# A change to a kernel

A Trainium2 kernel in Tile. Each change is traced through the code before it is run; then its result is given, and at the end why.

## The inputs

From the reference program:

~~~python
kernel_name = 'mk_recurrent_d1_jaxref_r4_19e06c'
def setup_inputs(seed: int=0):
    np.random.seed(seed)
    _w = jnp.asarray
    def _L0_attn_setup():
        import jax, jax.numpy as jnp
        import numpy as np
        EMBED_DIM = 256
        NUM_HEADS = 16
        CONTEXT = 250
        MAX_PERIOD = 10000.0
        HEAD_DIM = EMBED_DIM // NUM_HEADS
        def _apply_rope(q, k):
            B, H, T, D = q.shape
            ds = jnp.arange(D // 2, dtype=jnp.float32)
            freqs = jnp.exp(ds * (-np.log(MAX_PERIOD) * 2.0 / D))
            ts = jnp.arange(T, dtype=jnp.float32)
            ang = ts[:, None] * freqs[None, :]
            cos = jnp.cos(ang)
            sin = jnp.sin(ang)
            def rot(x):
                xr = x.reshape(B, H, T, D // 2, 2)
                xa, xb = (xr[..., 0], xr[..., 1])
                ya = xa * cos - xb * sin
                yb = xa * sin + xb * cos
                return jnp.stack([ya, yb], axis=-1).reshape(B, H, T, D)
            return (rot(q), rot(k))
        key = jax.random.key(seed)
        k1, k2, k3 = jax.random.split(key, 3)
        B, T = (2, 512)
        query = jax.random.normal(k1, (B, T, EMBED_DIM), jnp.float32)
        in_proj_w = jax.random.normal(k2, (3 * EMBED_DIM, EMBED_DIM), jnp.float32) * EMBED_DIM ** (-0.5)
        out_proj_w = jax.random.normal(k3, (EMBED_DIM, EMBED_DIM), jnp.float32) * EMBED_DIM ** (-0.5)
        return {'query': query, 'in_proj_w': in_proj_w, 'out_proj_w': out_proj_w}
    _L0_attn_in = _L0_attn_setup()
    def _L0_ffn_setup():
        import jax, jax.numpy as jnp
        import numpy as np
        import math
        D_IN = 256
        FEATURES = (1024, 1024, 256)
        BATCH, SEQ = (8, 512)
        def _conn_dense(kernel_bool, x):
            w = jnp.where(kernel_bool, jnp.float32(1.0), jnp.float32(-1.0))
            return x @ w
        key = jax.random.key(seed)
        kx, kk0, kk1, kk2 = jax.random.split(key, 4)
        x = jax.random.normal(kx, (BATCH, SEQ, D_IN), dtype=jnp.float32)
        k0 = jax.random.randint(kk0, (2 * D_IN, FEATURES[0]), 0, 2).astype(jnp.bool_)
        k1 = jax.random.randint(kk1, (FEATURES[0], FEATURES[1]), 0, 2).astype(jnp.bool_)
        k2 = jax.random.randint(kk2, (FEATURES[1], FEATURES[2]), 0, 2).astype(jnp.bool_)
        s0 = jnp.asarray(1.0 / math.sqrt(2 * D_IN), dtype=jnp.float32)
        s1 = jnp.asarray(1.0 / math.sqrt(FEATURES[0]), dtype=jnp.float32)
        s2 = jnp.asarray(1.0 / math.sqrt(FEATURES[1]), dtype=jnp.float32)
        return {'x': x, 'k0': k0, 'k1': k1, 'k2': k2, 's0': s0, 's1': s1, 's2': s2}
    _L0_ffn_in = _L0_ffn_setup()
    _d = {'L0_attn_query': _L0_attn_in['query'], 'L0_attn_in_proj_w': _L0_attn_in['in_proj_w'], 'L0_attn_out_proj_w': _L0_attn_in['out_proj_w'], 'L0_ffn_k0': _L0_ffn_in['k0'], 'L0_ffn_k1': _L0_ffn_in['k1'], 'L0_ffn_k2': _L0_ffn_in['k2'], 'L0_ffn_s0': _L0_ffn_in['s0'], 'L0_ffn_s1': _L0_ffn_in['s1'], 'L0_ffn_s2': _L0_ffn_in['s2']}
    _x0 = _d['L0_attn_query']
    _d['L0_attn_query'] = jax.random.normal(jax.random.fold_in(jax.random.key(seed), 1), (8, 512, 256), dtype=_x0.dtype)
    del _x0
    return _d
~~~

## The kernel

This version passes the check below. Parts that the changes do not touch are left out, as marked.

~~~python
import heapq
import itertools
from contextlib import ExitStack
import concourse.bass as bass
import concourse.tile as tile
from concourse import mybir
from concourse.bass import ds, ts
from concourse.masks import make_identity
from concourse._compat import with_exitstack
F32 = mybir.dt.float32
F32R = mybir.dt.float32r
F16 = mybir.dt.float16
U8 = mybir.dt.uint8
AF = mybir.ActivationFunctionType
ALU = mybir.AluOpType
HEADS = 16
CONTEXT = 250
MAX_PERIOD = 10000.0
EPS = 1e-5
MASKED = -1e30
LEAST, MOST = 1e-20, 1e30
LEAST_VAR = 1e-11
# ... lines 23 to 37 left out
):
    nc = tc.nc
    P = 128
    B, T, E = x.shape
    H = HEADS
    D = E // H
    NT = T // P
    EC = E // P
    F0, F1 = k0.shape[1], k1.shape[1]
    NF0, NF1 = F0 // P, F1 // P
    SEEN = (CONTEXT + P) // 2 * 2
    WIN = 3 * P
    NG = H // 4
    assert CONTEXT <= 2 * P and D == 16 and EC == 2 and NT == 4 and NG == 4
    const = ctx.enter_context(tc.tile_pool(name="const", bufs=1))
    xpool = ctx.enter_context(tc.tile_pool(name="xpool", bufs=1))
    one = ctx.enter_context(tc.tile_pool(name="one", bufs=1))
    stacks = ctx.enter_context(tc.tile_pool(name="stacks", bufs=2))
    turned = ctx.enter_context(tc.tile_pool(name="turned", bufs=1))
    work = ctx.enter_context(tc.tile_pool(name="work", bufs=2))
    small = ctx.enter_context(tc.tile_pool(name="small", bufs=4))
    hpool = ctx.enter_context(tc.tile_pool(name="hpool", bufs=1))
    probs = ctx.enter_context(tc.tile_pool(name="probs", bufs=2))
    dram = ctx.enter_context(tc.tile_pool(name="dram", bufs=2, space=bass.MemoryType.DRAM))
    PSUM = bass.MemoryType.PSUM
    ps_s = ctx.enter_context(tc.tile_pool(name="ps_s", bufs=2, space=PSUM))
    ps_o = ctx.enter_context(tc.tile_pool(name="ps_o", bufs=1, space=PSUM))
    ps_m = ctx.enter_context(tc.tile_pool(name="ps_m", bufs=3, space=PSUM))
    xs = {}
    def load_x(b, t):
        xs[b, t] = xpool.tile([P, E], F32, tag=f"x{t}", name=f"x_{b}_{t}")
        queue = nc.scalar if b == 0 and t >= NT // 2 else nc.sync
        queue.dma_start(xs[b, t], x[b, ts(t, P), :])
    raw = ctx.enter_context(ExitStack())
    raw_pool = raw.enter_context(tc.tile_pool(name="raw", bufs=1))
    s_sb = const.tile([P, 5], F32, name="s_sb")
    first_half, second_half = s_sb[:, 3:4], s_sb[:, 4:5]
    wqkv_sb = const.tile([P, EC, 3 * E], F32, name="wqkv_sb")
    wo_sb = const.tile([P, EC, E], F32, name="wo_sb")
    rope_sb = const.tile([P, 2, T], F32, name="rope_sb")
    kb0 = raw_pool.tile([P, 2 * EC, F0], U8, name="kb0")
    kb1 = raw_pool.tile([P, NF0, F1], U8, name="kb1")
    kb2 = raw_pool.tile([P, NF1, E], U8, name="kb2")
    for t in range(NT):
        load_x(0, t)
    nc.scalar.dma_start(s_sb, s)
    for n in (1, 0, 2):
        nc.scalar.dma_start(
            wqkv_sb[:, :, ts(n, E)], w_qkv[:, ts(n, E)].rearrange("(c p) f -> p c f", p=P)
        )
    nc.sync.dma_start(kb0, k0.rearrange("(c p) f -> p c f", p=P))
    nc.sync.dma_start(rope_sb, rope.rearrange("i p t -> p i t"))
    nc.scalar.dma_start(kb1, k1.rearrange("(c p) f -> p c f", p=P))
    nc.sync.dma_start(kb2, k2.rearrange("(c p) f -> p c f", p=P))
    nc.sync.dma_start(wo_sb, w_o.rearrange("(c p) f -> p c f", p=P))
    ident = const.tile([P, P], F32, name="ident")
    make_identity(nc, ident)
    ones = const.tile([P, NT], F32, name="ones")
    nc.gpsimd.memset(ones, 1.0)
    minus_half = const.tile([P, NT], F32, name="minus_half")
    nc.gpsimd.memset(minus_half, -0.5)
    v_pad = const.tile([P, NT, H // 2, 3, D], F32, name="v_pad")
    nc.gpsimd.memset(v_pad, 1.0)
    counts = const.tile([P, 3 * B], F32, name="counts")
    w0, w1, w2 = (
        {
            p: const.tile(shape, dt, name=f"w{i}{p}_sb")
            for p, dt in (("h", F16), ("l", F32R))
        }
        for i, shape in enumerate(([P, EC, F0], [P, NF0, F1], [P, NF1, E]))
    )
    sgn = const.tile([P, 3], F32, name="sgn")
    sgnx = const.tile([P, 1], F32, name="sgnx")
    sgn2 = const.tile([P, 3], F32, name="sgn2")
    sgnn = const.tile([P, 3], F32, name="sgnn")
    scales = const.tile([P, 2], F32, name="scales")
    def signs():
        nc.vector.tensor_scalar(sgn2, s_sb[:, 0:3], 0.0, None, ALU.is_gt)
        nc.vector.tensor_scalar(sgnn, s_sb[:, 0:3], 0.0, None, ALU.is_lt)
        nc.vector.tensor_tensor(sgn, sgn2, sgnn, ALU.subtract)
        nc.vector.tensor_scalar(sgnx, sgn[:, 0:1], X_SCALE, None, ALU.mult)
        nc.vector.tensor_scalar(sgn2, sgn, 2.0 * W1_SCALE, None, ALU.mult)
        nc.vector.tensor_scalar(sgnn, sgn, -W1_SCALE, None, ALU.mult)
    def make_w0h(c):
        nc.vector.tensor_tensor(w0["h"][:, c], kb0[:, c], kb0[:, EC + c], ALU.subtract)
    def make_w0l(c):
        nc.scalar.copy(w0["l"][:, c], w0["h"][:, c])
    def make_w1(f, p, engine):
        w, k = w1[p][:, :, ts(f, P)], kb1[:, :, ts(f, P)]
        if engine is nc.scalar:
            nc.scalar.activation(w, k, AF.Identity, bias=sgnn[:, 1:2], scale=sgn2[:, 1:2])
        else:
            engine.tensor_scalar(w, k, sgn2[:, 1:2], sgnn[:, 1:2], ALU.mult, ALU.add)
    def make_w2():
        for p in "hl":
            nc.gpsimd.tensor_scalar(w2[p], kb2, 2.0, -1.0, ALU.mult, ALU.add)
        mag = small.tile([P, 3], F32, tag="mag", name="mag")
        nc.vector.tensor_tensor(mag, s_sb[:, 0:3], sgn, ALU.mult)
        nc.vector.tensor_scalar(
            mag[:, 0:1], mag[:, 0:1], 8.0 / (X_SCALE * W1_SCALE), mag[:, 1:2],
            ALU.mult, ALU.mult,
        )
        nc.vector.tensor_tensor(scales[:, 0:1], mag[:, 0:1], s_sb[:, 2:3], ALU.mult)
        nc.vector.tensor_scalar(scales[:, 1:2], scales[:, 0:1], -1.0, None, ALU.mult)
    SEQ = 42.0
    L1, L2, L3 = 0.87, 3.45, 1.87
    states = {}
    quick = set()
    def warm(count_):
        pw = ps_o.tile([P, P], F32, tag="po", name="warm")
        for n in range(count_):
            nc.tensor.matmul(pw, ident, ident, start=(n == 0), stop=(n == count_ - 1))
    def run(pieces):
        clock, count_, due = 0.0, itertools.count(), []
        def follow(at, more):
            for delay, f in more if isinstance(more, list) else ():
                heapq.heappush(due, (at + delay, next(count_), f))
        for _, cost, f in sorted(pieces, key=lambda piece: piece[0]):
            while due and due[0][0] <= clock:
                at, _, g = heapq.heappop(due)
                follow(at, g())
# ... lines 159 to 161 left out
        while due:
            at, _, g = heapq.heappop(due)
            follow(at, g())
    def stats(b):
        st = states[b] = {}
        n = 2 if b == 0 else NT
        mv = small.tile([P, NT, 2], F32, tag="mv", name=f"mv_{b}")
        rstd = small.tile([P, NT], F32, tag="rstd", name=f"rstd_{b}")
        st["mv"], st["rstd"] = mv, rstd
        for t in range(NT):
            bn = small.tile([P, 6], F32, tag="bn", name=f"bn_{b}_{t}")
            nc.vector.bn_stats(bn, xs[b, t])
            nc.vector.bn_aggr(mv[:, t, :], bn)
            if (t + 1) % n == 0:
                part = rstd[:, t + 1 - n : t + 1]
                nc.vector.tensor_scalar(part, mv[:, t + 1 - n : t + 1, 1], EPS, None, ALU.add)
                nc.gpsimd.tensor_tensor(part, part, minus_half[:, :n], ALU.pow)
        if b > 0:
            enough(b)
    def enough(b):
        mv = states[b]["mv"]
        nc.vector.scalar_tensor_tensor(
            mv[:, :, 1], mv[:, :, 1], LEAST_VAR, ones, ALU.is_ge, ALU.mult,
            accum_out=counts[:, 2 * B + b : 2 * B + b + 1],
        )
    def norm(b, t):
        st = states[b]
        xn = st["xn", t] = work.tile([P, E], F32, tag="xn", name=f"xn_{b}_{t}")
        nc.vector.tensor_scalar(
            xn, xs[b, t], st["mv"][:, t, 0:1], st["rstd"][:, t : t + 1],
            ALU.subtract, ALU.mult,
        )
    def turn_x(b, t, plain=False):
        st = states[b]
        xn = st.pop(("xn", t))
        if t == 0:
            st["xT"] = one.tile([P, EC, T], F32, tag="xT", name=f"xT_{b}")
            if plain:
                st["xp"] = one.tile([P, EC, T], F32, tag="xl", name=f"xp_{b}")
            else:
                for p, dt in (("h", F16), ("l", F32R)):
                    st["x" + p] = one.tile([P, EC, T], dt, tag="x" + p, name=f"x{p}_{b}")
        if b == 0 and not plain and t < 2:
            pt = ps_s.tile([P, 2, T], F32, tag="sc", name=f"xnT_ps_{b}_{t}")
            pt = pt[:, 0, : EC * P].rearrange("p (c q) -> p c q", c=EC)
        else:
            pt = ps_m.tile([P, EC, P], F32, tag="mm", name=f"xnT_ps_{b}_{t}")
        for c in range(EC):
            nc.tensor.transpose(pt[:, c, :], xn[:, ts(c, P)], ident)
        if plain:
            nc.vector.tensor_copy(st["xT"][:, :, ts(t, P)], pt)
            nc.scalar.mul(st["xp"][:, :, ts(t, P)], pt, sgnx)
            return
        hi, lo = (st["x" + p][:, :, ts(t, P)] for p in "hl")
        xT = st["xT"][:, :, ts(t, P)]
        def high():
            nc.scalar.mul(hi, pt, sgnx)
        def parts_():
            nc.vector.tensor_copy(xT, pt)
            high()
        def low():
            nc.vector.scalar_tensor_tensor(lo, pt, sgnx, hi, ALU.mult, ALU.subtract)
        if b == 0:
            nc.scalar.copy(xT, pt)
            st["parts", t] = [high, low]
            if t + 1 == NT:
                first_parts(2, 3)
            return
        return [(0.0, parts_), (0.5, low)]
    def first_parts(*tiles):
        for t in tiles:
            for f in states[0].pop(("parts", t)):
                f()
    def project_v(b, t):
        st = states[b]
        v = ps_m.tile([P, H // 2, 2, D], F32, tag="mm", name=f"v_ps_{b}_{t}")
        for c in range(EC):
            nc.tensor.matmul(
                v.rearrange("p n s d -> p (n s d)"),
                st["xT"][:, c, ts(t, P)],
                wqkv_sb[:, c, 2 * E :],
                start=(c == 0),
                stop=(c == EC - 1),
            )
        return [(0.0, lambda: nc.scalar.copy(v_pad[:, t, :, 0:3:2, :], v))]
    def project(b, what, part):
        st = states[b]
        col = E * "qk".index(what) + P * "ab".index(part)
        if b == 0 and what == "q":
            ps = ps_s.tile([P, 2, T], F32, tag="sc", name=f"{what}{part}_ps_{b}")[:, 0]
        else:
            ps = ps_m.tile([P, T], F32, tag="mm", name=f"{what}{part}_ps_{b}")
        for c in range(EC):
            nc.tensor.matmul(
                ps, wqkv_sb[:, c, ds(col, P)], st["xT"][:, c, :],
                start=(c == 0), stop=(c == EC - 1),
            )
        m = turned.tile(
            [P, 2, T], F32, tag=f"m{part}", name=f"m_{what}{part}_{b}",
            bufs=2 if part == "a" else 1,
        )
        st[what, part] = m
        hi_after, lo_after = (4.0, 5.1) if b else (7, 8.2) if what == "k" else (6, 7.2)
        def times(i):
            nc.vector.tensor_tensor(
                m[:, i], ps, rope_sb[:, i if part == "a" else 1 - i], ALU.mult
            )
        def both():
            times(0)
            times(1)
            if part == "b":
                return [
                    (1.4, lambda: rotate(b, what)),
                    (hi_after, lambda: split_hi(b, what)),
                    (lo_after, lambda: split_lo(b, what)),
                ]
        return [(1.5 if b == 0 and what + part == "qb" else 0.0, both)]
    def rotate(b, what):
        st = states[b]
        m, n = st[what, "a"], st.pop((what, "b"))
        for i, op in enumerate((ALU.subtract, ALU.add)):
            nc.gpsimd.tensor_tensor(m[:, i], m[:, i], n[:, i], op)
    def to_dram(b, what, part, tile_):
        st = states[b]
        for turn in range(2 if what == "q" else 1):
            if part == 0:
                st["dram", what, turn] = dram.tile(
                    [P, 4, T], F32, tag=f"{what}{turn}", name=f"d{what}{turn}_{b}"
                )
            nc.sync.dma_start(
                st["dram", what, turn][:, ds(2 * (part ^ turn), 2), :], tile_.bitcast(F32)
            )
    def split_hi(b, what):
        st = states[b]
        hi = st["hi"] = turned.tile([P, 2, T], F32R, tag="hi", name=f"{what}h_{b}")
        nc.scalar.copy(hi, st[what, "a"])
        to_dram(b, what, 0, hi)
    def split_lo(b, what):
        st = states[b]
        m = st.pop((what, "a"))
        lo = m.bitcast(F32R)
        nc.vector.tensor_tensor(lo, m, st["hi"].bitcast(F32), ALU.subtract)
        to_dram(b, what, 1, lo)
    def stack(b, g):
        st = states[b]
        for what in ("k0", "q0", "q1"):
            t = stacks.tile([P, T], F32R, tag=what, name=f"{what}_{b}_{g}")
            rows = st["dram", what[0], int(what[1])][32 * g : 32 * g + 32]
            nc.sync.dma_start(t.bitcast(F32), rows.rearrange("p n t -> (p n) t"))
            st[what, g] = t
    def prepare(b, plain=False):
        if b == 0:
            at = dict(stats=-40, norm=-38, x=-36, k=0, q=3, v=9.2)
            dx, dp, dv = 1.0, 1.5, 1.5
        else:
            at = dict(stats=9 if b > 1 else 12, norm=14.5, x=16.5, k=22, q=25, v=SEQ + 0.6)
            dx, dp, dv = 1.5, 1.5, 1.0
            at = {n: SEQ * (b - 1) + f for n, f in at.items()}
        out = [(at["stats"], 0, lambda: stats(b))]
        for t in range(NT):
            out += [
                (at["norm"] + dx * t, 0, lambda t=t: norm(b, t)),
                (at["x"] + dx * t, 0.25, lambda t=t: turn_x(b, t, plain)),
                (at["v"] + dv * t, 0.87, lambda t=t: project_v(b, t)),
            ]
        for what in "kq":
            out += [
                (at[what], 1.75, lambda w=what: project(b, w, "a")),
                (at[what] + dp, 1.75, lambda w=what: project(b, w, "b")),
            ]
        return out
    def layer(b, name, src, w, f, part=0, parts_=1, cols=slice(0, T)):
        st = states[b]
        nc_in = w["l"].shape[1]
        if f == 0 and part == 0 and cols.start == 0:
            for p, dt in (("h", F16), ("l", F32R)):
                st[name + p] = hpool.tile(
                    [P, NF0, T], dt, tag=f"{name}{p}", name=f"{name}{p}_{b}"
                )
        if part == 0:
            st["h"] = ps_m.tile([P, T], F32, tag="mm", name=f"h_ps_{b}_{f}")
        ph = st["h"][:, cols]
        of_both = [(p, c) for p in "hl" for c in range(nc_in)]
        n = len(of_both)
        for k in range(n * part // parts_, n * (part + 1) // parts_):
            p, c = of_both[k]
            nc.tensor.matmul(
                ph, w[p][:, c, ts(f, P)], st[src + p][:, c, cols],
                start=(k == 0), stop=(k == n - 1),
            )
        if part + 1 < parts_:
            return
        hi, lo = (st[name + p][:, f, cols] for p in "hl")
        def low():
            nc.vector.scalar_tensor_tensor(lo, ph, 0.0, hi, ALU.max, ALU.subtract)
        high = lambda: nc.scalar.activation(hi, ph, AF.Relu)
        return [(0.0, high), (0.6 if f + 1 < NF0 else 0.0, low)]
    def outputs(b):
        n = 1 if b + 1 < B else 2
        return [(f, ts(half, T // n)) for half in range(n) for f in range(EC)]
    def beside(b, u, tag):
        st = states[b]
        if b + 1 == B and u % 2:
            return st[tag][:, T // 2 :]
        if b + 1 == B and u == 2 and tag == "xr":
            st[tag] = turned.tile([P, 2, T], F32, tag="mb", name=f"xr_{b}_{u}", bufs=1)[:, 0]
        else:
            st[tag] = work.tile([P, T], F32, tag=tag, name=f"{tag}_{b}_{u}", bufs=1)
        return st[tag][:, : T // 2] if b + 1 == B else st[tag]
    def residual(b, u):
        f, cols = outputs(b)[u]
        xr = states[b]["xr", u] = beside(b, u, "xr")
        nc.sync.dma_start(xr, x_t[b, ts(f, P), cols])
    def last(b, u, how):
        st = states[b]
        f, cols = outputs(b)[u]
        if how == "final":
            pz = ps_s.tile([P, 2, T], F32, tag="sc", name=f"z_ps_{b}_{u}")[:, 0, : T // 2]
        else:
            pz = ps_m.tile([P, T], F32, tag="mm", name=f"z_ps_{b}_{u}")
            if b + 1 == B:
                pz = pz[:, : T // 2]
        if how == "at once":
            for c in range(NF1):
                nc.tensor.matmul(
                    pz, w2["l"][:, c, ts(f, P)].bitcast(F32), st["h2p"][:, c, cols],
                    start=(c == 0), stop=(c == NF1 - 1),
                )
# ... lines 390 to 396 left out
        if cols.start == 0:
            st["gate of", f] = outs.tile([P, T], F32, tag=f"gate{f}", name=f"gate_{b}_{f}")
# ... lines 399 to 402 left out
            def ends():
                nc.scalar.activation(den, pz, AF.Exp, scale=scales[:, 1:2])
                nc.scalar.activation(den, den, AF.Identity, bias=1.0)
                return [(0.0 if u == 2 else 0.88, ready)]
            def ready():
                nc.vector.reciprocal(den, den)
                nc.vector.scalar_tensor_tensor(
                    gate, pz, scales[:, 0:1], den, ALU.mult, ALU.mult
                )
            return [(0.0, ends)]
        def scale():
            nc.vector.tensor_scalar(gate, pz, scales[:, 0:1], None, ALU.mult)
            if how != "later":
                return [(7.5 if u == 0 else 11.0, lambda: gate_ready(b, u))]
        return [(0.0, scale)]
    def plain_ffn(b):
        st = states[b]
        for name, src, w in (("h1p", "xp", w0["l"]), ("h2p", "h1p", w1["l"])):
            h = st[name] = hpool.tile(
# ... lines 422 to 424 left out
            for f in range(NF0):
                ps = ps_m.tile([P, T], F32, tag="mm", name=f"f_h_{b}_{f}")
# ... lines 427 to 432 left out
    def gate_ready(b, u):
        st = states[b]
# ... lines 435 to 437 left out
        width = T // 2 if b + 1 == B else T
        def add():
            nc.gpsimd.tensor_scalar(den, den, 1.0, None, ALU.add)
            return [(0.9 + 1.1 * k, lambda k=k: invert_(k)) for k in range(2)]
        def invert_(k):
            part = den[:, ts(k, width // 2)]
            nc.vector.reciprocal(part, part)
            if k == 1:
                return [(1.8, lambda: nc.gpsimd.tensor_tensor(gate, gate, den, ALU.mult))]
        return [(0.5, add)]
    HALF = NF1 * L2 / 2 + 2 * L3
    def last_at(b, u):
        if b + 1 < B:
            return SEQ * (b + 1) + 4 * L1 * (u + 1) + 2 * L3 * u
        return SEQ * b + NF0 * L1 + NT * L3 + HALF * (u // 2 + 1) - 2 * L3 + L3 * (u % 2)
    def late(b, u):
        if b + 1 == B:
            return last_at(b, 3) + L3 + 0.9 * u
        return SEQ * (b + 1) + (33.5 + 6.4 * u if b + 2 < B else 19.2 + 5.0 * u)
    def finish_ffn(b, u, how):
        quick.add(last_at(b, u))
        out = [(last_at(b, u), L3 * (2 if b + 1 < B else 1), lambda: last(b, u, how))]
        if how == "later":
            out.append((late(b, u) - 4.5, 0, lambda: gate_ready(b, u)))
        return out
# ... lines 463 to 507 left out
    used = [[n for n, step_ in enumerate(steps) if g in {x[0] for x in step_}] for g in range(NG)]
    pending = []
    def once(f):
        calls = [f]
        return lambda: calls.pop()() if calls else None
    def scores(b, i):
        st = states[b]
        sc = [
            ps_s.tile([P, 2, T], F32, tag="sc", name=f"sc_{b}_{i}_{half}")
# ... lines 517 to 519 left out
        for g, j, first, n in steps[i]:
# ... lines 521 to 533 left out
    def exponentials(b, i, sc, n):
        p = probs.tile([P, 4, T], F32, tag="p", name=f"p_{b}_{i}")
        def exps():
            half_of(0)
            return [(0.3, second)]
        def half_of(half):
            nc.scalar.activation(
                p[:, 2 * half : 2 * half + 2, :n], sc[half][:, :, :n], AF.Exp,
                scale=D ** -0.5,
            )
# ... lines 544 to 548 left out
        for g, j, first, n in steps[i]:
# ... lines 550 to 564 left out
    def v_columns(j, g, r):
        of_pair = v_pad[:, j, 4 * (g // 2) + r].rearrange("p three d -> p (three d)")
        return of_pair[:, ds(D * (g % 2), 2 * D)]
    over = []
    def values(b, i, p):
        st = states[b]
        blocks, off = [], 0
        for g, j, first, n in steps[i]:
# ... lines 573 to 579 left out
        if now[0][1:3] == (0, 0):
            st["po"] = ps_o.tile([P, T], F32, tag="po", name=f"po_{b}_{g}")
            st["group"] = g
        po = st["po"]
        done = i >= used[g][-1]
        for k, (_, j, first, n, p_, off) in enumerate(now):
            for r in range(4):
                nc.tensor.matmul(
                    po[32 * r : 32 * r + 32, ds(j * P + first, n)],
                    v_columns(j, g, r),
                    p_[:, r, ds(off, n)],
                    start=(j == 0),
                    stop=(done and k == len(now) - 1),
                    skip_group_check=True,
                )
        if done:
            return [(0.0, lambda: keep(b, g, po))]
    def keep(b, g, po):
        st = states[b]
        if g % 2 == 0:
            for name, rows in (("V", first_half), ("S", second_half)):
                tile_ = st["half", name] = outs.tile(
                    [P, T], F32, tag=f"{name}{g // 2}", name=f"{name}_{b}_{g}",
                    bufs=2 if name == "V" else 1,
                )
                nc.scalar.mul(tile_, po, rows)
        else:
            for name, rows in (("V", second_half), ("S", first_half)):
                tile_ = st[name, g // 2] = st.pop(("half", name))
                nc.vector.scalar_tensor_tensor(tile_, po, rows, tile_, ALU.mult, ALU.add)
    def flush():
        if pending:
            *before, of_step = pending.pop()
            for f in before:
                f()
            return values(*of_step)
    def step(b, i):
        sc, n = scores(b, i)
        had = len(pending)
        more = flush() or []
        p, masks, exps = exponentials(b, i, sc, n)
        pending.append((exps, masks, (b, i, p)))
        return [(-0.7 if had else 0.0, exps)] + more
    def attention(b, among):
        first, end = SEQ * b + (20.6 if b == 0 else 0.0), ends_at(b)
        inside = sorted((at, cost) for at, cost, _ in among if first <= at < end)
        whole = sum(cost for _, cost in inside)
        times, done = [], 0.0
        places = {}
        for at, cost in inside:
            if at in quick or b == 0:
                places[at] = done
            done += cost
        for n in range(len(steps)):
            at = min(places, key=lambda at: abs(places[at] * len(steps) - whole * n))
            del places[at]
            times.append(at - 0.01)
        out = []
        for n in range(len(steps)):
            out.append((times[n], 1.7, lambda n=n: step(b, n)))
        for g in range(NG):
            at = times[used[g - 2][-1]] + 0.01 if g > 1 else first - (10.0 if b else 2.0)
            if b and g == 1:
                at = first + 0.01
            out.append((at, 0, lambda g=g: stack(b, g)))
        if b + 1 == B:
            out.append((end, 0.7, flush))
        return out
    def ends_at(b):
        return SEQ * b + (30.0 if b + 1 == B else SEQ)
    def invert(b, pair, n):
        part = states[b]["S", pair][:, ts(n, T // 4)]
        nc.vector.reciprocal(part, part)
    def divide(b, pair):
        st = states[b]
        V, S = st["V", pair], st["S", pair]
        R = turned.tile([P, 2, T], F32, tag="hi", name=f"R_{b}_{pair}")[:, 0]
        nc.vector.stream_shuffle(R, S, [(n + D) % 32 for n in range(32)])
        def product():
            nc.gpsimd.tensor_tensor(V, V, R, ALU.mult)
            return [(3.0 if b + 1 < B else 0.0, below)]
        def below():
            nc.gpsimd.tensor_scalar(R, S, 1 / MOST, None, ALU.is_ge)
            return [(4.0 if b + 1 < B else 1.5, count)]
        def count():
            n = 2 * b + pair
            nc.vector.scalar_tensor_tensor(
                R, S, 1 / LEAST, R, ALU.is_le, ALU.mult, accum_out=counts[:, n : n + 1]
            )
        return [(2.0, product)]
    def project_o(b, u, final=False):
        st = states[b]
        f, cols = outputs(b)[u]
        xr = st["xr", u]
        pp = ps_m.tile([P, T], F32, tag="mm", name=f"att_ps_{b}_{u}")
        if b + 1 == B:
            pp = pp[:, : T // 2]
        for c in range(EC):
            nc.tensor.matmul(
                pp, wo_sb[:, c, ts(f, P)], st["V", c][:, cols],
                start=(c == 0), stop=(c == EC - 1),
            )
        if final and u in (1, 2):
            if u == 1:
                st["att"] = turned.tile([P, 2, T], F32, tag="ma", name=f"att_{b}", bufs=2)
            att = st["att"][:, u - 1, : T // 2]
            def out_of_psum():
                y = st["gate", u]
                nc.scalar.copy(att, pp)
                nc.gpsimd.tensor_tensor(y, y, att, ALU.mult)
                adder = nc.vector if u == 1 else nc.gpsimd
                adder.tensor_tensor(y, y, xr, ALU.add)
                nc.sync.dma_start(out_t[b, ts(f, P), cols], y)
            return [(0.0, out_of_psum)]
        def product():
            y = st["gate", u]
            nc.vector.tensor_tensor(y, pp, y, ALU.mult)
            return [(0.0 if final else 0.5, store)]
        def store():
            y = st.pop(("gate", u))
            very_last = final and u + 1 == len(outputs(b))
            adder, queue = (nc.vector, nc.scalar) if very_last else (nc.gpsimd, nc.sync)
            adder.tensor_tensor(y, y, xr, ALU.add)
            queue.dma_start(out_t[b, ts(f, P), cols], y)
        return [(0.0, product)]
    def finish(b, final=False):
        out = []
        for u in range(len(outputs(b))):
            out.append((
                late(b, u), 1.75 if b + 1 < B else 0.87,
                lambda u=u: project_o(b, u, final),
            ))
        return out
    def divisions(b):
        out = []
        for pair in range(2):
            if b + 1 < B:
                first, d = (SEQ * b + 30.0, 2.0) if pair == 0 else (SEQ * (b + 1) + 4.2, 2.0)
            else:
                first, d = SEQ * b + (20.0 if pair == 0 else 30.6), 1.3
            for n in range(4):
                out.append((first + d * n, 0, lambda p=pair, n=n: invert(b, p, n)))
            out.append((first + d * 4, 0, lambda p=pair: divide(b, p)))
        return out
    whole = small.tile([1, 1], mybir.dt.int32, tag="whole", name="whole")
    def add_up():
        total = ps_m.tile([1, 3 * B], F32, tag="mm", name="total")
        nc.tensor.matmul(total, ones[:, 0:1], counts, start=True, stop=True)
        found_f = small.tile([1, 1], F32, tag="found", name="found_f")
        nc.vector.tensor_reduce(found_f, total, mybir.AxisListType.X, ALU.add)
        nc.vector.tensor_copy(whole, found_f)
    outs = None
    def swap():
        nonlocal outs
        raw.close()
        outs = ctx.enter_context(tc.tile_pool(name="outs", bufs=1))
    everything = [
        (-34.6, 0, signs), (-40.5, 0, lambda: warm(9)), (-34.7, 0, lambda: warm(2)),
        (-32.5, 0, lambda: warm(1)), (-31.0, 0, lambda: enough(0)),
        (-32.7, 0, lambda: first_parts(0, 1)),
        (19.2, 0, make_w2), (22.5, 0, swap), (SEQ * (B - 1) + 45.0, 0, add_up),
    ]
    for c in range(EC):
        everything += [
            (-34.4 if c == 0 else -32.8, 0, lambda c=c: make_w0h(c)),
            (-32.9 if c == 0 else -32.6, 0, lambda c=c: make_w0l(c)),
        ]
    for w, f, at, engine in (
        ("l", 0, -20, nc.gpsimd), ("l", 1, -19, nc.gpsimd), ("l", 2, 5.1, nc.gpsimd),
        ("h", 0, -17, nc.scalar), ("h", 1, -16, nc.scalar), ("h", 2, 5.2, nc.gpsimd),
        ("l", 3, 11.8, nc.gpsimd), ("l", 4, 11.9, nc.gpsimd), ("l", 5, 12.0, nc.gpsimd),
        ("l", 6, 19.3, nc.gpsimd), ("l", 7, 19.4, nc.gpsimd), ("h", 3, 15.2, nc.scalar),
        ("h", 4, 17.0, nc.scalar), ("h", 5, 18.7, nc.scalar), ("h", 6, 20.4, nc.scalar),
        ("h", 7, 22.2, nc.scalar),
    ):
        everything.append((at, 0, lambda f=f, w=w, e=engine: make_w1(f, w, e)))
    for b in range(B):
        everything += prepare(b) + ffn(b)
        for u in range(len(outputs(b))):
            how = "later" if b + 1 < B else "soon" if u < 2 else "final"
            everything += finish_ffn(b, u, how)
        for t in range(NT):
            if b + 1 < B:
                at = SEQ * b + 1.5 if b else 2.0
                everything.append((at + t, 0, lambda b=b, t=t: load_x(b + 1, t)))
        everything += divisions(b) + finish(b, b + 1 == B)
    for b in range(B):
        everything += attention(b, everything)
    ET = mybir.EngineType
# ... lines 769 to 772 left out
    def shifted(b, g, t, r, po):
        st = states[b]
        row = slice(32 * r, 32 * r + 32)
        j0 = max(0, t - 2)
        n = (t + 1 - j0) * P
        h = 4 * g + r
        sc = ps_s.tile([P, 2, T], F32, tag="sc", name=f"f_sc_{b}_{t}_{h}")
        for turn in range(2):
            nc.tensor.matmul(
                sc[:, 0, :n],
                st[f"q{turn}", g][row, ts(t, P)],
                st["k0", g][row, ds(j0 * P, n)],
                start=(turn == 0),
                stop=(turn == 1),
            )
        p = probs.tile([P, 4, WIN], F32, tag="p", name=f"f_p_{b}_{t}_{h}")
        x_, e, eT = p[:, 0, :n], p[:, 1, :n], p[:, 2, :]
        nc.scalar.copy(x_, sc[:, 0, :n])
        off = (t - j0) * P
        nc.gpsimd.affine_select(
            out=x_, in_=x_, compare_op=ALU.is_ge, fill=MASKED,
            base=off, pattern=[[-1, n]], channel_multiplier=1,
        )
        nc.gpsimd.affine_select(
            out=x_, in_=x_, compare_op=ALU.is_ge, fill=MASKED,
            base=CONTEXT - 1 - off, pattern=[[1, n]], channel_multiplier=-1,
        )
        top = small.tile([P, 1], F32, tag="top", name=f"f_top_{b}_{t}_{h}")
# ... lines 801 to 803 left out
        pt = ps_s.tile([P, 2, T], F32, tag="sc", name=f"f_pt_{b}_{t}_{h}")
# ... lines 805 to 815 left out
    with tc.If(found < n_rows):
        for b in range(B):
# ... lines 818 to 823 left out
            for g in range(NG):
                stack(b, g)
                po = ps_o.tile([P, T], F32, tag="po", name=f"f_po_{b}_{g}")
# ... lines 827 to 832 left out
def _rope(t, d):
    import numpy as np
    i = np.arange(d // 2, dtype=np.float32)
    freqs = np.exp(i * np.float32(-np.log(MAX_PERIOD) * 2.0 / d)).astype(np.float32)
    ang = np.arange(t, dtype=np.float32)[:, None] * freqs[None, :]
    both = np.stack([np.cos(ang).T, np.sin(ang).T])
    return np.tile(both, (1, HEADS, 1)).astype(np.float32)
def kernel(**inputs):
# ... lines 841 to 845 left out
    B, T, E = x.shape
    D = E // HEADS
# ... lines 848 to 851 left out
    s = np.tile(np.array(scales + [0, 0], np.float32), (128, 1))
# ... lines 853 to 869 left out
    for name, a in laid_out.items():
        a = np.ascontiguousarray(a)
        arrays[f"in_{name}_dram"] = a
        args.append(
            nc.dram_tensor(
# ... lines 875 to 877 left out
    args.append(nc.dram_tensor("out_dram", (B, E, T), F32, kind="ExternalOutput").ap())
# ... lines 879 to 883 left out
~~~

## The check

Each version is built for the chip and then run in the instruction-level simulator with its race detector on. The run must end, and the outputs must be finite and agree with the reference within bounds. A version can fail by a data race, a semaphore race, a deadlock, NaN or inf, wrong values, a read of memory that it has not written, or a refusal by the build. The simulator fills memory that was never written with NaN and refuses most reads of bytes that still belong to an earlier tile. Tile gives a tile its slot at its first write; tiles of one tag take their slots in the order in which the code first writes them, while other ready work may be reordered; a deadlock over slots is found when the kernel is built.

## Change 1, to the kernel above

~~~diff
--- before.py
+++ after.py
@@ -99,6 +99,8 @@
     v_pad = const.tile([P, NT, H // 2, 3, D], F32, name="v_pad")
     nc.gpsimd.memset(v_pad, 1.0)
     counts = const.tile([P, 3 * B], F32, name="counts")
+    moments = const.tile([P, 2, 32], F32, name="moments")
+    nc.gpsimd.memset(moments, 0.0)
     w0, w1, w2 = (
         {
             p: const.tile(shape, dt, name=f"w{i}{p}_sb")
@@ -165,35 +167,61 @@
     def stats(b):
         st = states[b] = {}
         n = 2 if b == 0 else NT
-        mv = small.tile([P, NT, 2], F32, tag="mv", name=f"mv_{b}")
-        rstd = small.tile([P, NT], F32, tag="rstd", name=f"rstd_{b}")
-        st["mv"], st["rstd"] = mv, rstd
+        mv = st["mv"] = moments[:, b % 2, : 3 * NT].rearrange("p (i t) -> p t i", t=NT)
         for t in range(NT):
             bn = small.tile([P, 6], F32, tag="bn", name=f"bn_{b}_{t}")
             nc.vector.bn_stats(bn, xs[b, t])
-            nc.vector.bn_aggr(mv[:, t, :], bn)
+            nc.vector.bn_aggr(mv[:, t, 1:3], bn)
             if (t + 1) % n == 0:
-                part = rstd[:, t + 1 - n : t + 1]
-                nc.vector.tensor_scalar(part, mv[:, t + 1 - n : t + 1, 1], EPS, None, ALU.add)
+                part = mv[:, t + 1 - n : t + 1, 0]
+                nc.vector.tensor_scalar(part, mv[:, t + 1 - n : t + 1, 2], EPS, None, ALU.add)
                 nc.gpsimd.tensor_tensor(part, part, minus_half[:, :n], ALU.pow)
         if b > 0:
             enough(b)
     def enough(b):
         mv = states[b]["mv"]
         nc.vector.scalar_tensor_tensor(
-            mv[:, :, 1], mv[:, :, 1], LEAST_VAR, ones, ALU.is_ge, ALU.mult,
+            mv[:, :, 2], mv[:, :, 2], LEAST_VAR, ones, ALU.is_ge, ALU.mult,
             accum_out=counts[:, 2 * B + b : 2 * B + b + 1],
         )
+    raw_xT = {}
+    def load_xT(b):
+        raw_xT[b] = one.tile([P, EC, T], F32, tag="xT", name=f"xT_{b}")
+        nc.sync.dma_start(raw_xT[b], x_t[b].rearrange("(c p) t -> p c t", p=P))
+    def lay_down(b):
+        turned_ = small.tile([P, 32], F32, tag="turned", name=f"moments_{b}")
+        nc.vector.transpose(turned_, moments[:, b % 2])
+        d = states[b]["moments"] = dram.tile([2 * NT, P], F32, tag="moments", name=f"d_{b}")
+        for q in range(P // 32):
+            nc.sync.dma_start(d[:, ts(q, 32)], turned_[32 * q : 32 * q + 2 * NT, :])
+    def lay_over(b):
+        st = states[b]
+        of_all = st["of_all"] = turned.tile(
+            [P, 2, T], F32, tag="mb", name=f"of_all_{b}", bufs=1
+        )
+        d = st["moments"].rearrange("(i t) p -> i (t p)", i=2)
+        nc.sync.dma_start(of_all, d.partition_broadcast(P))
+    def norm_turned(b, c):
+        st = states[b]
+        if c == 0:
+            st["xT"] = raw_xT.pop(b)
+            for p, dt in (("h", F16), ("l", F32R)):
+                st["x" + p] = one.tile([P, EC, T], dt, tag="x" + p, name=f"x{p}_{b}")
+        xT = st["xT"][:, c]
+        for i, op in ((1, ALU.subtract), (0, ALU.mult)):
+            nc.vector.tensor_tensor(xT, xT, st["of_all"][:, i], op)
+        hi, lo = (st["x" + p][:, c] for p in "hl")
+        def low():
+            nc.vector.scalar_tensor_tensor(lo, xT, sgnx, hi, ALU.mult, ALU.subtract)
+        return [(0.8, lambda: nc.scalar.mul(hi, xT, sgnx)), (1.3, low)]
     def norm(b, t):
-        st = states[b]
-        xn = st["xn", t] = work.tile([P, E], F32, tag="xn", name=f"xn_{b}_{t}")
+        mv, xn = states[b]["mv"], xs[b, t]
         nc.vector.tensor_scalar(
-            xn, xs[b, t], st["mv"][:, t, 0:1], st["rstd"][:, t : t + 1],
-            ALU.subtract, ALU.mult,
+            xn, xn, mv[:, t, 1:2], mv[:, t, 0:1], ALU.subtract, ALU.mult
         )
     def turn_x(b, t, plain=False):
         st = states[b]
-        xn = st.pop(("xn", t))
+        xn = xs.pop((b, t))
         if t == 0:
             st["xT"] = one.tile([P, EC, T], F32, tag="xT", name=f"xT_{b}")
             if plain:
@@ -201,7 +229,7 @@
             else:
                 for p, dt in (("h", F16), ("l", F32R)):
                     st["x" + p] = one.tile([P, EC, T], dt, tag="x" + p, name=f"x{p}_{b}")
-        if b == 0 and not plain and t < 2:
+        if not plain and t < 2:
             pt = ps_s.tile([P, 2, T], F32, tag="sc", name=f"xnT_ps_{b}_{t}")
             pt = pt[:, 0, : EC * P].rearrange("p (c q) -> p c q", c=EC)
         else:
@@ -213,28 +241,24 @@
             nc.scalar.mul(st["xp"][:, :, ts(t, P)], pt, sgnx)
             return
         hi, lo = (st["x" + p][:, :, ts(t, P)] for p in "hl")
-        xT = st["xT"][:, :, ts(t, P)]
-        def high():
-            nc.scalar.mul(hi, pt, sgnx)
-        def parts_():
-            nc.vector.tensor_copy(xT, pt)
-            high()
-        def low():
-            nc.vector.scalar_tensor_tensor(lo, pt, sgnx, hi, ALU.mult, ALU.subtract)
-        if b == 0:
-            nc.scalar.copy(xT, pt)
-            st["parts", t] = [high, low]
-            if t + 1 == NT:
-                first_parts(2, 3)
-            return
-        return [(0.0, parts_), (0.5, low)]
+        nc.scalar.copy(st["xT"][:, :, ts(t, P)], pt)
+        st["parts", t] = [
+            lambda: nc.scalar.mul(hi, pt, sgnx),
+            lambda: nc.vector.scalar_tensor_tensor(lo, pt, sgnx, hi, ALU.mult, ALU.subtract),
+        ]
+        if t + 1 == NT:
+            first_parts(2, 3)
     def first_parts(*tiles):
         for t in tiles:
             for f in states[0].pop(("parts", t)):
                 f()
     def project_v(b, t):
         st = states[b]
-        v = ps_m.tile([P, H // 2, 2, D], F32, tag="mm", name=f"v_ps_{b}_{t}")
+        if b == 0:
+            v = ps_s.tile([P, 2, T], F32, tag="sc", name=f"v_ps_{b}_{t}")[:, 0, :E]
+            v = v.rearrange("p (n s d) -> p n s d", s=2, d=D)
+        else:
+            v = ps_m.tile([P, H // 2, 2, D], F32, tag="mm", name=f"v_ps_{b}_{t}")
         for c in range(EC):
             nc.tensor.matmul(
                 v.rearrange("p n s d -> p (n s d)"),
@@ -244,18 +268,24 @@
                 stop=(c == EC - 1),
             )
         return [(0.0, lambda: nc.scalar.copy(v_pad[:, t, :, 0:3:2, :], v))]
-    def project(b, what, part):
+    def project(b, what, part, half=None):
         st = states[b]
         col = E * "qk".index(what) + P * "ab".index(part)
         if b == 0 and what == "q":
             ps = ps_s.tile([P, 2, T], F32, tag="sc", name=f"{what}{part}_ps_{b}")[:, 0]
+        elif half == 1:
+            ps = st.pop(part)
         else:
             ps = ps_m.tile([P, T], F32, tag="mm", name=f"{what}{part}_ps_{b}")
-        for c in range(EC):
-            nc.tensor.matmul(
-                ps, wqkv_sb[:, c, ds(col, P)], st["xT"][:, c, :],
-                start=(c == 0), stop=(c == EC - 1),
-            )
+            st[part] = ps
+        for cols in [slice(0, T)] if half is None else [ts(half, T // 2)]:
+            for c in range(EC):
+                nc.tensor.matmul(
+                    ps[:, cols], wqkv_sb[:, c, ds(col, P)], st["xT"][:, c, cols],
+                    start=(c == 0), stop=(c == EC - 1),
+                )
+        if half == 0:
+            return
         m = turned.tile(
             [P, 2, T], F32, tag=f"m{part}", name=f"m_{what}{part}_{b}",
             bufs=2 if part == "a" else 1,
@@ -310,25 +340,41 @@
             nc.sync.dma_start(t.bitcast(F32), rows.rearrange("p n t -> (p n) t"))
             st[what, g] = t
     def prepare(b, plain=False):
-        if b == 0:
+        if b == 0 or plain:
             at = dict(stats=-40, norm=-38, x=-36, k=0, q=3, v=9.2)
-            dx, dp, dv = 1.0, 1.5, 1.5
+            dp, dv = 1.5, 1.5
         else:
-            at = dict(stats=9 if b > 1 else 12, norm=14.5, x=16.5, k=22, q=25, v=SEQ + 0.6)
-            dx, dp, dv = 1.5, 1.5, 1.0
+            at = dict(load=9, stats=9, down=10.5, over=12, norm=16.8, k=21.8, q=24.8, v=SEQ + 0.6)
+            if b == 1:
+                at.update(load=18.65, stats=15, down=16.8, over=18.7, norm=24.2, k=27, q=29)
+            dp, dv = 1.5, 1.0
             at = {n: SEQ * (b - 1) + f for n, f in at.items()}
         out = [(at["stats"], 0, lambda: stats(b))]
+        if "over" in at:
+            out += [
+                (at["load"], 0, lambda: load_xT(b)), (at["down"], 0, lambda: lay_down(b)),
+                (at["over"], 0, lambda: lay_over(b)),
+                (at["norm"], 0, lambda: norm_turned(b, 0)),
+                (at["norm"] + 1.2, 0, lambda: norm_turned(b, 1)),
+            ]
         for t in range(NT):
-            out += [
-                (at["norm"] + dx * t, 0, lambda t=t: norm(b, t)),
-                (at["x"] + dx * t, 0.25, lambda t=t: turn_x(b, t, plain)),
-                (at["v"] + dv * t, 0.87, lambda t=t: project_v(b, t)),
-            ]
+            if "over" not in at:
+                out += [
+                    (at["norm"] + t, 0, lambda t=t: norm(b, t)),
+                    (at["x"] + t, 0.25, lambda t=t: turn_x(b, t, plain)),
+                ]
+            out.append((at["v"] + dv * t, 0.87, lambda t=t: project_v(b, t)))
         for what in "kq":
-            out += [
-                (at[what], 1.75, lambda w=what: project(b, w, "a")),
-                (at[what] + dp, 1.75, lambda w=what: project(b, w, "b")),
-            ]
+            for n, part in enumerate("ab"):
+                if b == 0 and what == "k" and not plain:
+                    out += [
+                        (-34.3 + 0.1 * n, 0.87, lambda p=part: project(b, "k", p, 0)),
+                        (at["k"] + dp * n, 0.87, lambda p=part: project(b, "k", p, 1)),
+                    ]
+                else:
+                    out.append((
+                        at[what] + dp * n, 1.75, lambda w=what, p=part: project(b, w, p),
+                    ))
         return out
     def layer(b, name, src, w, f, part=0, parts_=1, cols=slice(0, T)):
         st = states[b]
@@ -638,7 +684,9 @@
         for n in range(len(steps)):
             out.append((times[n], 1.7, lambda n=n: step(b, n)))
         for g in range(NG):
-            at = times[used[g - 2][-1]] + 0.01 if g > 1 else first - (10.0 if b else 2.0)
+            at = times[used[g - 2][-1]] + 0.01 if g > 1 else first - (
+                2.0 if b == 0 else 4.0 if b == 1 else 9.0
+            )
             if b and g == 1:
                 at = first + 0.01
             out.append((at, 0, lambda g=g: stack(b, g)))
~~~

### Trace

1. The diff, in order.
   - `moments` [128,2,32] F32 joins `const`, with a memset to 0.
   - `stats`/`enough` write views of `moments` instead of `mv`/`rstd`.
   - `load_xT` writes tag `xT`. `lay_down` uses small tag `turned` and DRAM tag `moments`. `lay_over` uses tag `mb`. `norm_turned` writes `xT`, `xh`, `xl`.
   - `norm` works in place on `xs`, and `turn_x` pops `xs`.
   - `project_v(0)` moves to PSUM tag `sc`.
   - `project` gains `half`, holding `mm` tiles between two calls.
   - `prepare` gets new times, and `stack` times move.

2. Layout of `moments`. For b=3 the slice is `[:, 1, :12]`, viewed as `p t i` with t=4, so element (t,i) lies at 4i+t. `bn_aggr(mv[:, t, 1:3])` writes mean to 4+t and variance to 8+t. `part` is i=0, columns 0 to 3, and holds variance+EPS, then the power -0.5. With n=2 for b=0, parts are columns 0:2 and 2:4. `norm` subtracts `mv[:, t, 1:2]` and multiplies by `mv[:, t, 0:1]`, which are mean and reciprocal deviation. `enough` overwrites only columns 8 to 11. The operands are SBUF F32; GpSimd touches no PSUM. The indices are consistent.

3. Could the transpose read unwritten columns, or scramble tokens? The memset fills all 64 columns per partition. VectorE transposes in 32×32 blocks, so `turned_[32q+j, p]` is `moments[32q+p, b%2, j]`. The DMA takes rows 32q to 32q+7 into `d[:, 32q:32q+32]`: q=0 fills columns 0:32, q=1 32:64, q=3 96:128. So `d[4i+t, p]` is complete. Regrouped as `i (t p)` it is [2,512] with token t*128+p, and broadcast it is [128,2,512], the shape of `of_all`. Index 0 is reciprocal deviation, 1 the mean. The loop `((1, subtract), (0, mult))` uses them in that order.

4. Are the DRAM write and read ordered? The same queue would not do it: the Trainium skill's DMA page says a DMA that reads what an earlier one wrote needs that one's completion semaphore. Here `d` is a pool tile, written by four DMAs and read by a fifth, so Tile's access history gives the read its waits, just as for the `dq`/`dk` tiles.

5. `load_xT`: `x_t[b]` is [256,512], already sliced that way by `residual`. Rearranged it is [128,2,512], equal to `raw_xT`. The tag has one slot. For b=1 the load is at 18.65, while the last readers of `xT_0` are `project_v(0,3)` at 13.7 and q at 4.5. For b=2 the load is at 51, while `project_v(1,t)` runs at 42.6 to 45.6. For b=7 these are 261 against 252.6 to 255.6. All old readers precede in code, so the slot is released without a cycle.

6. Does `of_all` collide in tag `mb`, also one slot? For b=1, `lay_over` is at 18.7, after `m_qb_0` (4.5, delayed 1.5, rotation 1.4 later). Its reads are at 24.2 and 25.4, before `m_kb_1` at 28.5. For b=2 the write is at 54, the reads at 58.8 and 60.0, and `m_kb_2` at 65.3; `m_qb_1` was at 30.5. The final `xr` use belongs to b=7, whose q ends near 279. The order of residuals sits in omitted lines, but it was after q before, and q moved 0.2 earlier. No reader of an older tile is emitted after its successor.

7. `norm_turned` for b=2 creates `xh`/`xl` at 58.8; the old code did so at 58.5. For b=1 it is 24.2 against 16.5. The readers are the layers of b-1, whose exact pieces are omitted, but a later write cannot cut them short. The next readers, layers of b starting about `SEQ * b`, come after 60.0+1.3 for b=2 and 26.7 for b=1. `project` k at 27 follows both in-place normalisations of 24.2 and 25.4.

8. Half projections. `turn_x(0,0)` and `(0,1)` run at -36 and -35, with `nc.scalar.copy` to `xT` immediate. Half 0 at -34.3 (a) and -34.2 (b) reads columns 0:256, exactly tiles 0 and 1. Half 1 at 0 and 1.5 reads 256:512 after tiles 2 and 3 (-34, -33). Each half has its own start and stop. The second start clears the bank's written bits, though not its data, and half 0 is already finished, so no sum is lost. Parts a and b have separate tiles. `st[part]` is set in the `else` branch and popped by half 1.

9. Can the held `mm` slots deadlock? There are three: `ka`, `kb`, `xnT_2` fill them, and `xnT_3` is the fourth. Its transposes need `xnT_2` released, yet `first_parts(2, 3)` is emitted after those transposes and after the scalar copy of tile 3. A cycle would require hi(2) or low(2) to depend on tile 3. They depend only on `xnT_2`, `sgnx` (signs at -34.6) and their own outputs. They are ready work, and the scheduler may place them ahead of the blocked copy on ScalarE. Then `xnT_2` frees, `xnT_3` enters, half 1 becomes ready and `ka`/`kb` free. Layer tiles before time 0, if any in omitted `ffn`, rotate through the remaining slot, each evacuated by work that needs no later `mm` tile. This closes, provided readiness governs scheduling as stated.

10. `sc` tiles: `xnT_0`, `xnT_1` take two slots and release at -32.7; q takes them at 3 and 4.5; v takes them at 9.2 to 13.7; scores begin about 20.6. The v view is 256 columns as 8×2×16, matching `v_pad[:, t, :, 0:3:2, :]`. One bank per output.

11. `stack` needs the DRAM tiles complete in Python order. b=2: q part b at 68.3, plus 5.1 gives 73.4, and the stack is at 84-9=75. b=1: 30.5+5.1=35.6 against 38. The old margin was 0.4, now 1.6 and 2.4. Tag `hi`: b=1's last split at 35.6 precedes `divide(0,0)` at 38.

12. In-place `norm(0,t)`: statistics at -40 have read `xs` and the dependency orders the overwrite. `load_x(1,t)` from 2.0 follows the transposes. The plain path uses `norm` and `turn_x` as b=0 does, with the unhalved k branch; its caller is partly omitted. `attention(0)` picks places from pieces in [20.6,42); removed and added pieces there nearly balance (norm_turned adds two, one turn leaves), so running out is unlikely.

13. Space: `xn` (2×1024 bytes) and `mv`/`rstd` leave; 256 and 4×128 bytes arrive. The space shrinks.

14. Weighing: no certain fault emerged. The riskiest new access is the fourth `mm` tile `xnT_3` with two slots held; it closes because `first_parts(2, 3)` frees `xnT_2` independently of tile 3. Left over are acceptance of the strided `bn_aggr` output and of the F32 block transpose. The forecast is a pass.

Verdict before the run: it passes the check (chance of passing: 80 in 100).

### Result

The version deadlocked.

~~~text
DeadlockException: Deadlock detected!
Tile xnT_ps_0_3_209 (needed by I-210, InstMatmult from kernel.py::238) is waiting for a slot of tag 'mm' of pool 'ps_m' (bufs=3); all of that tag's slots are held by ka_ps_0_199, kb_ps_0_202, xnT_ps_0_2_205.
Tile x_1_3_259 (needed by I-260, InstDMACopy from kernel.py::70) is waiting for a slot of tag 'x3' of pool 'xpool' (bufs=1); all of that tag's slots are held by x_0_3_109.
If the tiles on a line above must be live at the same time, raise bufs= for their tag or give some of them another tag.
  line 927, in kernel: with tile.TileContext(nc) as tc:
~~~

## Trying a fix

The first line says that I-210, a transpose of `xnT_ps_0_3`, waits for tag `mm` of `ps_m` (3 slots), held by `ka_ps_0`, `kb_ps_0` and `xnT_ps_0_2`. The new half projections at -34.3 and -34.2 keep `ka` and `kb` until 0 and 1.5, so only `xnT_ps_0_2` can give way. Its last readers, `high` and `low` of tile 2, are emitted by `first_parts(2, 3)`, after tile 3's transposes and ScalarE copy. Step 9 trusted that they would overtake that blocked copy; the run contradicts this. The second line follows: `x_0_3` holds `x3` because its transposes have not run, so `x_1_3` waits. A repair must emit tile 2's readers before tile 3's first write. A fourth slot would spend another bank, and dropping the halves would undo the change.

~~~diff
--- before.py
+++ after.py
@@ -247,6 +247,6 @@
             lambda: nc.vector.scalar_tensor_tensor(lo, pt, sgnx, hi, ALU.mult, ALU.subtract),
         ]
-        if t + 1 == NT:
-            first_parts(2, 3)
+        if t >= 2:
+            first_parts(t)
     def first_parts(*tiles):
         for t in tiles:
~~~

Tile 2's two readers now stand ahead of I-210 and need only `xnT_ps_0_2`, `sgnx` from `signs` at -34.6 and their own outputs, so the third slot returns without tile 3. `x_0_3` then frees for `x_1_3`. No tile or byte is added. The later DRAM round trip may still show a fault. A pass is more likely than not. Chance of passing: 70 in 100.

The patched version passed the check.

The pass confirms that emitting tile 2's two readers ahead of tile 3's transposes frees the slot in time; the patched version was not run on a chip. It does not show why those readers had stayed behind. The patch cures the fault and keeps the half projections. It only puts tile 2's two readers, `hi` and `lo`, ahead of tile 3's transposes and plain copy in the code. Two sentences of the try need correction. A fourth `mm` slot was not merely costly: `ps_s` takes 2 × 2 banks, `ps_o` 1 and `ps_m` 3, which are all 8 banks of PSUM. The word "must" was too strong, since the message offers another tag for one of the tiles. No other printed line needs the same mend.

## Why change 1 failed

The rule, from the code and the message: when every slot of a tag is held, one must come free through work that the waiting tile does not hold up. Work that stands behind that tile in the code may be hoisted, but this is not assured, and here it did not happen. In the kernel before the change no half projection held `mm`. Only tile 2 held a slot when tile 3 asked for one, and the k projections came after both readers were emitted, so the late `first_parts(2, 3)` did no harm.

On a chip. The build stops while the instructions are being ordered, so no program exists and nothing reaches a chip.

The trace in hindsight. Step 9 counted the slots correctly, then closed the suspicion with "the scheduler may place them ahead of the blocked copy on ScalarE". Reordering was taken as a guarantee. The step asked only whether hi(2) or low(2) depends on tile 3's data. The order in the code, with all three slots held and the last reader of each behind tile 3's transposes, showed the risk before the run, and step 14 repeated the closure as its ground for a pass.

Steps 6, 7 and 11 add delays to piece times, but `for _, cost, f in sorted(...)` drops the time after sorting. Delayed work is released against `clock`, which starts at 0.0 and whose advance is not printed (lines 159 to 161 are left out). Those margins are therefore not established as stated, though the patched version passed with the same times. The trace named no second fault.

To carry over. When a change holds tiles of a shared tag across later pieces, count the live tiles at each new tile of that tag. If the count, the new tile included, exceeds `bufs`, emit every access of one held tile before the waiting writer, or give a tile another tag or the tag another slot where there is room. Do not rely on the scheduler to hoist a reader.
